# A change to a kernel

A Trainium2 kernel in raw Bass. Each change is traced through the code before it is run; then its result is given, and at the end why.

## The inputs

From the reference program:

~~~python
kernel_name = 'mk_hybrid_d1_jaxref_r8_8c02e3'
~~~

The reference program's inputs, by name, type and shape:

~~~text
L0_attn_a_x: float32 [8, 512, 128]
L0_attn_a_W_qkv: float32 [128, 384]
L0_attn_a_W_out: float32 [128, 128]
L0_attn_b_w_qkv: float32 [384, 128]
L0_attn_b_w_ky: float32 [128, 128]
L0_attn_b_w_proj: float32 [128, 128]
L0_ffn_sg_w: float32 [256, 128]
L0_ffn_su_w: float32 [256, 128]
L0_ffn_sd_w: float32 [128, 256]
L0_ffn_router_w: float32 [8, 128]
L0_ffn_routing_bias: float32 [8]
L0_ffn_wg: float32 [8, 256, 128]
L0_ffn_wu: float32 [8, 256, 128]
L0_ffn_wd: float32 [8, 128, 256]
~~~

## The kernel

This version passes the check below. Parts that the changes do not touch are left out, as marked.

~~~python
from contextlib import ExitStack
import numpy as np
import concourse.bass as bass
from concourse import mybir
F32 = mybir.dt.float32
F32R = mybir.dt.float32r
I32 = mybir.dt.int32
ALU = mybir.AluOpType
ACT = mybir.ActivationFunctionType
AX = mybir.AxisListType
B, T, D = 8, 512, 128
H, HD = 16, 8
TT = T // 128
# ... lines 14 to 25 left out
CHUNKS_1, CHUNKS_2 = (4, 4), (3, 3, 2)
MOST = TT * max(*CHUNKS_1, *CHUNKS_2)
# ... lines 28 to 52 left out
    tables["before"] = np.tile(np.tril(np.ones((ROUTED, ROUTED)), -1).reshape(1, -1), (128, 1))
# ... lines 54 to 63 left out
def build(nc, x_in, ins, out):
    ctx = ExitStack()
    with ctx:
        def sb(name, shape, dtype=F32):
            return ctx.enter_context(nc.sbuf_tensor(name, shape, dtype))
        def sem(name):
            return ctx.enter_context(nc.semaphore(name))
# ... lines 71 to 73 left out
        x_res = sb("x_res", [128, (B + 2) * TT * D])
        const = {k: sb(k, [128, w], F32R if k == "earlier" else F32) for k, w in CONSTANTS.items() if not k.startswith("rope")}
        w = {k: sb(k, [128, n]) for k, n in WEIGHTS.items()}
        ident = const["identity"]
        stats = sb("stats", [128, TT, 6])
        mean_var = sb("mean_var", [128, TT, 2])
        var_eps = sb("var_eps", [128, TT])
        neg_half = sb("neg_half", [128, TT])
        rstd = sb("rstd", [128, TT])
        x_hat = sb("x_hat", [128, TT, D])
        xT = sb("xT", [128, T])
# ... lines 85 to 87 left out
        def signals(engine, prefix, passed=1.0, **steps):
            made = [(sem(f"{prefix}_{name}"), k) for name, k in steps.items()]
# ... lines 90 to 94 left out
        stacks = sb("stacks", [128, 4 * GROUPS * T], F32R)
        ring_a = sb("ring_a", [128, 12 * T])
        ring_b = sb("ring_b", [128, 12 * T])
        r_rows = sb("r_rows", [128, 8 * T])
        values = sb("values", [128, 2, TT, H, OW])
        eps_once, eps_twice = sb("eps_once", [128, 1]), sb("eps_twice", [128, 1])
        kv_bd = ring_b[:, 8 * T:8 * T + D + H]
        oT = sb("oT", [128, T])
        o_tok = sb("o_tok", [128, TT, D])
# ... lines 104 to 107 left out
        loaded_x = [sem(f"loaded_x{n}") for n in range(4)]
        loaded_first, loaded = sem("loaded_first"), sem("loaded")
        setup, set_zero, set_values = sem("setup"), sem("set_zero"), sem("set_values")
# ... lines 111 to 113 left out
        class Norm:
            def __init__(self, name, used, used_count, used_before=0):
# ... lines 116 to 121 left out
                self.go = sem(f"{name}_go")
# ... lines 123 to 205 left out
        def a_tensor_step(pe, b):
# ... lines 207 to 214 left out
            if 1 <= b - AHEAD - 1 <= ffn_1.early:
                ffn_1.tensor_logits(pe, b - AHEAD - 1)
# ... lines 217 to 223 left out
            if b == 8:
                ffn_1.tensor_ranks(pe, 0)
            if b < B:
                a_project_q(pe, b + 1)
            if 1 <= b - AHEAD <= ffn_1.early:
                ffn_1.turn(pe, b - AHEAD)
# ... lines 230 to 274 left out
        def a_vector_step(v, b):
            if 1 <= b - AHEAD <= ffn_1.early:
                ffn_1.vector_bias(v, b - AHEAD)
# ... lines 278 to 284 left out
            if 1 <= b - AHEAD - 1 <= ffn_1.early:
                ffn_1.vector_logits_of(v, b - AHEAD - 1)
# ... lines 287 to 290 left out
            if b == 7:
                ffn_1.vector_first(v, 0)
            if b == 8:
                ffn_1.vector_gates(v, 0)
                ffn_1.vector_pages(v, 0)
                ffn_1.vector_rows(v, 0)
# ... lines 297 to 300 left out
            if 1 <= b - AHEAD <= ffn_1.early:
                ffn_1.vector_low(v, b - AHEAD)
# ... lines 303 to 306 left out
            if 1 <= b - AHEAD + 1 <= ffn_1.early:
                ffn_1.vector_stats(v, b - AHEAD + 1)
            if b == 7:
                ffn_1.vector_second(v, 0)
            if b == 8:
                ffn_1.vector_stats(v, ffn_1.first_late)
                ffn_1.vector_experts(v, 0)
# ... lines 314 to 329 left out
        def a_scalar_step(a, b):
# ... lines 331 to 336 left out
            if 1 <= b - AHEAD <= ffn_1.early:
                ffn_1.scalar_hat(a, b - AHEAD)
            if b <= B:
                a_exponential(a, b, 1)
            if b == 7:
                ffn_1.scalar_exp(a, 0)
            if 1 <= b - AHEAD <= ffn_1.early:
                ffn_1.scalar_parts(a, b - AHEAD)
            if b > 1:
                a_copy_output(a, b)
            if b < B:
                a_exponential(a, b + 1, 0)
        def attn_a_scalar(a):
            na.scalar_copy(a, 1, 7)
            a_exponential(a, 1, 0)
            for b in A_STEPS:
                a_scalar_step(a, b)
        def attn_a_pool(p):
            na.pool_rstd(p, 1)
            nc.gpsimd.memset(x_res[:, B * TT * D:], 0.0).then_inc(set_zero, 1)
            na.pool_rstd(p, 2)
            for b in range(1, B + 1):
                if b + 2 <= B:
                    na.pool_rstd(p, b + 2)
                if 1 <= b - AHEAD + 1 <= ffn_1.early:
                    ffn_1.pool_rstd(p, b - AHEAD + 1)
                if b == 4:
                    p.wait_ge(loaded, 16 * len(rest_loads))
                    nc.gpsimd.tensor_copy(const["earlier"][:], earlier_room).then_inc(split_low, 1)
                if b in (5, 6):
                    g = b - 5
                    whole, high, low = w["w_expert"][:, g * INNER:(g + 1) * INNER], w_shared[:, g, 0, :], w_shared[:, g, 1, :]
                    nc.gpsimd.tensor_copy(high, whole).then_inc(split_high, 1)
                    p.wait_ge(split_high, g + 1)
                    nc.gpsimd.tensor_tensor(low, whole, high.bitcast(F32), ALU.subtract).then_inc(split_low, 1)
# ... lines 372 to 377 stand in the diff
        w_shared = sb("w_shared", [128, 2, 2, INNER], F32R)
        x_rows = r_rows[:].rearrange("p (r t n) -> p r t n", r=B, t=TT)
        fetched = r_rows[:].rearrange("p (r a t n) -> p r a t n", r=4, a=2, t=TT)
        slot_rows = ring_a[:, 0:4 * T].rearrange("p (r s n) -> p r s n", r=4, s=4)
        x_turned = ring_a[:, 4 * T:6 * T].rearrange("p (r n) -> p r n", r=2)
        y_out = sb("y_out", [128, 2, 4, 128])
        silu_out = ring_b[:, 0:2 * T].rearrange("p (r n) -> p r n", r=2)
        hidden = ring_b[:, 4 * T:12 * T].rearrange("p (r n) -> p r n", r=8)
        hidden_turned = ring_b[:, 2 * T:4 * T].rearrange("p (r n) -> p r n", r=2)
        parts = sb("parts", [128, 2, 2, T], F32R)
        f_stats, f_mean_var = sb("f_stats", [128, TT, 6]), sb("f_mean_var", [128, TT, 2])
        f_var_eps, f_rstd, f_nbias, nbias = (sb(k, [128, TT]) for k in ("f_var_eps", "f_rstd", "f_nbias", "nbias"))
        chosen = sb("chosen", [128, MOST * ROUTED], F32R)
        rows_of = sb("rows_of", [128, 2, B * TT], I32)
        gate = sb("gate", [128, 2, B * TT])
        table = sb("table", [1, 2, PAGES], I32)
        by_expert = lambda ap: ap.rearrange("p (t e) -> p t e", e=ROUTED)
        logit_room, passed_room = spare(ROUTED * B * TT), spare(ROUTED * MOST)
        work_room = spare(5 * ROUTED * MOST)
        route_room, picked_room = work_room[:, 0:3 * ROUTED * MOST], work_room[:, 3 * ROUTED * MOST:]
        reached = work_room[0:1, 0:PAGES * ROUTED].rearrange("p (s e) -> p s e", s=PAGES)
        best_room, choice_room = spare(6 * MOST), spare(2 * ROUTED * MOST)
        above_room, place_room, row_f_room = spare(ROUTED * MOST), spare(ROUTED * MOST), spare(2 * MOST)
        sums_room = picked_room[:, 0:2 * ROUTED * ROUTED].rearrange("p (f a e) -> p f a e", f=2, a=ROUTED)
        pages_new, pages_before, pages_end = (spare(2 * ROUTED).rearrange("p (f e) -> p f e", f=2) for _ in range(3))
        over, ahead, limit, room_left, next_row, next_free, opened = (spare(ROUTED) for _ in range(7))
        page_expert, passed_all = spare(PAGES)[0:1], spare(PAGES)[0:1]
        PRODUCTS = ((0, 0), (0, 1), (1, 0))
        CHOSEN, GATED = 14, 18
        PAGED = {"first": 29, "middle": 25, "last": 25}
        RANKS_READ = {"first": 33, "middle": 36, "last": 28}
        ROWS = {"first": 37, "middle": 32, "last": 32}
        SOON_TABLE = 45
        LINKS = {"first": 49, "middle": 42, "last": 38}
        LEAD_STEPS = 12
        SCALAR_LEAD = {1: -11, 2: -10, 4: -7, 6: -6, 8: -5, 10: -4, 11: -1}
        VECTOR_LEAD = {0: -12, 5: -3, 6: -6, 8: -5, 9: -2, 10: -4}
        TENSOR_LEAD = {3: -8, 5: -7, 7: -6, 9: -5}
        class NothingFollows:
            takes_rest = False
            def tensor_step(self, pe, n):
                pass
            def scalar_step(self, a, n):
                pass
            def vector_step(self, v, n):
                pass
            def pool_step(self, p, n):
                pass
        rows_back = [sem(f"rows_back{k}") for k in range(4)]
        x_loaded = [sem(f"x_loaded{k}") for k in range(4)]
        y_stored = [sem(f"y_stored{k}") for k in range(2)]
        class Experts:
            def __init__(self, name, previous, chunks, shared_first, shared_after, adds_after, led=False):
                self.previous, self.led, self.chunks = previous, led, chunks
                self.shared_first, self.shared_after, self.adds_after = shared_first, shared_after, adds_after
                self.following = NothingFollows()
                self.all_pairs, self.all_quads = (PAGES + 1) // 2, (PAGES + 3) // 4
# ... lines 435 to 440 stand in the diff
                (self.turned, self.logits, self.ranks, self.gate_up, self.quad_turned, self.h_turned, self.down,
                 self.shared_y) = (sem(f"{name}_{k}") for k in (
                     "turned", "logits", "ranks", "gate_up", "quad_turned", "h_turned", "down", "shared_y"))
                (self.hat, self.xT_ready, self.x_high, self.exp_ready, self.silu, self.quad_copied, self.h_copied,
                 self.quad_out) = (sem(f"{name}_{k}") for k in (
                     "hat", "xT_ready", "x_high", "exp_ready", "silu", "quad_copied", "h_copied", "quad_out"))
                (self.stats_done, self.mean_done, self.var_ready, self.bias_ready, self.x_low, self.logit_ready, self.chain,
                 self.hidden, self.shared_x, self.first_x, self.x) = (sem(f"{name}_{k}") for k in (
                     "stats_done", "mean_done", "var_ready", "bias_ready", "x_low", "logit_ready", "chain", "hidden",
                     "shared_x", "first_x", "x"))
                self.rstd_ready, self.sent_soon, self.sent = (sem(f"{name}_{k}") for k in ("rstd_ready", "sent_soon", "sent"))
                self.quads_earlier = previous.all_quads if led else 0
                self.batches_earlier = B if led else 0
                self.columns = {}
                self.items, self.down_bank, self.turn_bank_order = self.orders()
            def orders(self):
                items = [("shared", b, c) for b in self.shared_first for c in range(IC)]
                down = [("shared", b) for b in self.shared_first]
                late_turn = lambda n: [("turn", self.batch_turned(n))] if self.first_late <= self.batch_turned(n) <= B else []
                turns = [user for n in range(self.offset) for user in late_turn(n)] + [("quad", 0)]
                for j in range(self.all_pairs):
                    items.append(("pair", j))
                    if j > 1 and j % 2 == 0:
                        down.append(("quad", j // 2 - 1))
                    if j % 2 == 0 and j // 2 + 1 < self.all_quads:
                        turns.append(("quad", j // 2 + 1))
                    for b in self.shared_after.get(j, ()):
                        items += [("shared", b, c) for c in range(IC)]
                        down.append(("shared", b))
                    turns += late_turn(j + self.offset)
                down.append(("quad", self.all_quads - 1))
                return items, down, turns
            def batch_turned(self, n):
                return n + self.first_late - 1
            def wait_batch(self, eng, b):
                eng.wait_ge(self.x, b)
            def first_of(self, c):
                return 1 + sum(self.chunks[:c])
            def last_of(self, c):
                return sum(self.chunks[:c + 1])
            def chunk_ending(self, b):
                return [c for c in range(len(self.chunks)) if b <= self.last_of(c)][0]
            def tiles(self, c):
                return TT * self.chunks[c]
            def own(self, c):
                return slice((self.first_of(c) - 1) * TT, self.last_of(c) * TT)
            def kind(self, c):
                return "first" if c == 0 else "last" if c == len(self.chunks) - 1 else "middle"
# ... lines 489 to 492 left out
            def turn_room(self, b):
                return bank((0 if self.led else 4) if self.is_early(b) else 6)
            def logit_bank(self, b):
                return psum[:, (1 if self.led else 4) if self.is_early(b) else 7, 0:TT * ROUTED]
            def rank_room(self, c, first, last):
                return psum[:, 7 if c == len(self.chunks) - 1 else 4, (MOST + first) * ROUTED:(MOST + last) * ROUTED]
            def parts_of(self, b):
                at = 2 * T * (b - 1)
                if self.led and b in (5, 6):
                    return parts[:, b - 5]
                if self.led and b > 6:
                    at = 2 * T * (b - 3)
                return stacks[:, at:at + 2 * T].rearrange("p (a n) -> p a n", a=2)
            def turned_x(self, b):
                return x_rows[:, B - 1].rearrange("p t n -> p (t n)") if not self.led and self.is_early(b) else xT[:]
# ... lines 508 to 523 left out
            def wait_down_bank(self, pe, user):
                at = self.down_bank.index(user)
                if at == 0:
                    c = len(self.chunks) - 2
# ... lines 528 to 544 left out
            def turn(self, pe, b):
                pe.wait_ge(self.hat, TT * b)
                if self.is_early(b):
                    if b > 1:
                        pe.wait_ge(self.x_low, b - 1)
                        if not self.led:
# ... lines 551 to 556 left out
            def tensor_logits(self, pe, b):
                pe.wait_ge(loaded, 16 * len(rest_loads))
                pe.wait_ge(self.xT_ready, b)
                if not self.led and self.is_early(b):
# ... lines 561 to 567 left out
            def tensor_ranks(self, pe, c):
                pe.wait_ge(self.chain, self.chain_at(c, CHOSEN))
                pe.wait_ge(split_low, 1)
                earlier, ones = const["earlier"][:, 0:128], const["earlier"][:, 128:256]
                some = lambda first, last: chosen[:, first * ROUTED:last * ROUTED]
                gt = self.tiles(c)
                nc.tensor.matmul(self.rank_room(c, 0, gt), earlier, some(0, gt), start=True, stop=False, skip_group_check=True)
                for n in range(1, gt + 1):
                    mm = nc.tensor.matmul(self.rank_room(c, n, gt + 1), ones, some(0, gt + 1 - n), start=False, stop=n == gt,
                                          skip_group_check=True)
                mm.then_inc(self.ranks, 1)
            def shared_gate_up(self, pe, b, c):
# ... lines 580 to 584 left out
                elif k == 0 and self.led:
                    last = len(self.chunks) - 2
# ... lines 587 to 610 left out
            def pair_gate_up(self, pe, j):
# ... lines 612 to 616 left out
                if n == self.quads_soon:
                    pe.wait_ge(self.chain, self.chain_at(len(self.chunks) - 1, LINKS["last"]))
# ... lines 619 to 628 left out
            def pair_turn(self, pe, j):
                k = self.items.index(("pair", j))
                if j == 0:
                    self.previous.wait_done(pe)
# ... lines 633 to 637 left out
                        mm = nc.tensor.transpose(bank(5)[:, at:at + 128], hidden[:, k % 8, at:at + 128], ident[:])
                mm.then_inc(self.h_turned, 1)
            def pair_down(self, pe, j):
                pe.wait_ge(self.h_copied, j + 1)
                if j % 2 == 0:
                    self.wait_down_bank(pe, ("quad", j // 2))
                for m, i in enumerate(self.pair_slots(j)):
                    for c in range(IC):
                        at = (m * IC + c) * 128
                        mm = nc.tensor.matmul(tiles(bank(4))[:, i % 4, :], hidden_turned[:, j % 2, at:at + 128],
                                              w["w_expert"][:, bass.ds(self.columns[j][m] + (2 * INNER + c * D), D)],
                                              start=c == 0, stop=c == IC - 1)
                mm.then_inc(self.down, 1)
            def tensor_shared(self, pe, b):
                self.shared_gate_up(pe, b, 0)
                self.shared_gate_up(pe, b, 1)
                self.shared_down(pe, b)
            def lead_turn(self, pe, k):
                if 1 <= k - 1 <= self.early:
                    self.turn(pe, k - 1)
                if k in (9, 14):
                    self.tensor_ranks(pe, (9, 14).index(k))
            def lead_tensor(self, pe, k):
                if 1 <= k - 2 <= self.early:
                    self.tensor_logits(pe, k - 2)
                if k - 17 in self.shared_first:
                    self.tensor_shared(pe, k - 17)
            def late_tensor(self, pe, n):
                if self.first_late <= n + self.first_late - 2 <= B:
                    self.tensor_logits(pe, n + self.first_late - 2)
                if self.first_late <= self.batch_turned(n) <= B:
                    self.turn(pe, self.batch_turned(n))
            def tensor(self, pe):
                if self.led:
                    self.previous.wait_done(pe)
                else:
                    for n, b in enumerate(self.shared_first):
                        self.shared_gate_up(pe, b, 0)
                        if n > 0:
                            self.shared_down(pe, b - 1)
                        self.shared_gate_up(pe, b, 1)
                        self.late_tensor(pe, n)
                    self.shared_down(pe, self.shared_first[-1])
                self.quad_turn(pe, 0)
                for j in range(self.all_pairs):
                    self.pair_gate_up(pe, j)
                    if j + self.offset == self.scored + 1:
                        self.tensor_ranks(pe, len(self.chunks) - 1)
                    if j > 0:
                        self.pair_turn(pe, j - 1)
                    if j > 1:
                        self.pair_down(pe, j - 2)
                    if j % 2 == 0 and j // 2 + 1 < self.all_quads:
                        self.quad_turn(pe, j // 2 + 1)
                    for b in self.shared_after.get(j, ()):
                        self.tensor_shared(pe, b)
                    self.late_tensor(pe, j + self.offset)
                    if j - self.lead_from in TENSOR_LEAD:
                        self.following.tensor_step(pe, TENSOR_LEAD[j - self.lead_from])
                self.pair_down(pe, self.all_pairs - 2)
                self.pair_turn(pe, self.all_pairs - 1)
                self.pair_down(pe, self.all_pairs - 1)
                for n in range(self.all_pairs - self.lead_from, LEAD_STEPS):
                    if n in TENSOR_LEAD:
                        self.following.tensor_step(pe, TENSOR_LEAD[n])
            def scalar_hat(self, a, b):
                a.wait_ge(self.bias_ready, b)
                for t in range(TT):
                    nc.scalar.activation(x_rows[:, b - 1, t, :], xs(b, t), ACT.Identity, bias=f_nbias[:, t:t + 1],
                                         scale=f_rstd[:, t:t + 1]).then_inc(self.hat, 1)
            def scalar_parts(self, a, b):
                a.wait_ge(self.turned, b)
                a.wait_ge(self.logits, b - 1)
                nc.scalar.copy(self.turned_x(b), self.turn_room(b)).then_inc(self.xT_ready, 1)
                if self.led and b in (5, 6):
                    self.previous.wait_parts_stored(a)
                nc.scalar.copy(self.parts_of(b)[:, 0, :], self.turn_room(b)).then_inc(self.x_high, 1)
            def scalar_exp(self, a, c):
                first, last = self.first_of(c) - 1, self.last_of(c)
# ... lines 717 to 761 left out
            def lead_scalar(self, a, k):
# ... lines 763 to 768 left out
                if k - 17 in self.shared_first:
                    self.scalar_shared(a, k - 17)
            def late_scalar(self, a, n):
                if n == self.scored:
                    self.scalar_exp(a, len(self.chunks) - 1)
                if self.first_late + n <= B:
                    self.scalar_hat(a, self.first_late + n)
                if self.first_late <= self.batch_turned(n) <= B:
                    self.scalar_parts(a, self.batch_turned(n))
            def scalar(self, a):
                if not self.led:
                    for n, b in enumerate(self.shared_first):
                        self.scalar_shared(a, b)
                        self.late_scalar(a, n)
                self.quad_copy(a, 0)
                for j in range(self.all_pairs):
                    self.pair_silu(a, j)
                    if j > 0:
                        self.pair_copy(a, j - 1)
                    if j % 2 == 0 and j // 2 + 1 < self.all_quads:
                        self.quad_copy(a, j // 2 + 1)
                    if j % 2 == 1 and j > 2:
                        self.quad_evict(a, (j - 3) // 2)
                    if j % 2 == 0 and j > 3:
                        self.quad_store(a, (j - 4) // 2)
                    for b in self.shared_after.get(j, ()):
                        self.scalar_shared(a, b)
                    self.late_scalar(a, j + self.offset)
                    if j - self.lead_from in SCALAR_LEAD:
                        self.following.scalar_step(a, SCALAR_LEAD[j - self.lead_from])
                self.pair_copy(a, self.all_pairs - 1)
                self.quad_store(a, self.all_quads - 2)
                self.quad_evict(a, self.all_quads - 1)
                self.quad_store(a, self.all_quads - 1)
                for n in range(self.all_pairs - self.lead_from, LEAD_STEPS):
                    if n in SCALAR_LEAD:
                        self.following.scalar_step(a, SCALAR_LEAD[n])
            def pool_rstd(self, p, b):
                p.wait_ge(self.var_ready, b)
                nc.gpsimd.tensor_tensor(f_rstd[:], f_var_eps[:], neg_half[:], ALU.pow).then_inc(self.rstd_ready, 1)
            def send(self, p, c, first=0, last=None):
                if first == 0:
                    p.wait_ge(self.chain, self.chain_at(c, ROWS[self.kind(c)]))
                    if c == 0:
                        p.wait_ge(x_zeroed, 16)
                gt, at = self.tiles(c), self.own(c).start
                for k in range(first, 2 * gt if last is None else min(last, 2 * gt)):
                    n, t = divmod(k, gt)
# ... lines 817 to 822 stand in the diff
                    out=fetched[:, b % 4, n, t, :], out_offset=None,
                    in_=y_sorted[0:pages_of(self.last_of(self.chunk_ending(b))) * 128, :],
                    in_offset=bass.IndirectOffsetOnAxis(ap=rows_of[:, n, at:at + 1], axis=0)
                    ).then_inc(rows_back[b % 4], 16)
            def wait_fetch(self, p, b):
                c = self.chunk_ending(b)
# ... lines 829 to 835 stand in the diff
                if b > 4:
                    p.wait_ge(self.x, b - 4)
            def fetch(self, p, b):
                self.wait_fetch(p, b)
# ... lines 840 to 847 stand in the diff
                    self.wait_fetch(p, b)
                self.fetch_tile(p, b, k // TT, k % TT)
            def lead_pool(self, p, k):
                if 1 <= k + 1 <= self.early:
                    self.pool_rstd(p, k + 1)
                if k == 15:
                    self.pool_rstd(p, self.first_late)
                if 11 <= k < 19:
                    self.send(p, 0, 3 * (k - 11), 3 * (k - 10))
                if 19 <= k:
                    self.send(p, 1, 3 * (k - 19), 3 * (k - 18))
            def pool(self, p):
                if self.led:
                    self.send(p, 1, 3 * (2 * DUS + 3 - 19))
# ... lines 862 to 868 stand in the diff
                    nc.gpsimd.memset(values[:], 0.0).then_inc(set_values, 1)
# ... lines 870 to 876 stand in the diff
                    sp.wait_ge(a_feat, 2 * (B + 1))
                for n in range(self.all_quads):
                    first, many = self.quad_slots(n)
                    if n == 0:
                        sp.wait_ge(self.sent_soon, 16 * 2 * self.tiles(0))
                    if n == self.quads_soon:
                        sp.wait_ge(self.sent, 16 * 2 * (TT * B - self.tiles(0)))
                    if n > 3:
                        sp.wait_ge(self.quad_turned, n - 3)
                    sp.dma_start(slot_rows[:, n % 4, 0:many, :],
                                 x_sorted[first * 128:(first + many) * 128, :].rearrange("(s p) d -> p s d", p=128)
                                 ).then_inc(x_loaded[n % 4], 16)
            def vector_stats(self, v, b):
                self.previous.wait_batch(v, b)
                for t in range(TT):
                    nc.vector.bn_stats(f_stats[:, t, :], xs(b, t)).then_inc(self.stats_done, 1)
                v.wait_ge(self.stats_done, TT * b)
                v.wait_ge(self.hat, TT * (b - 1))
                for t in range(TT):
                    nc.vector.bn_aggr(f_mean_var[:, t, :], f_stats[:, t, :]).then_inc(self.mean_done, 1)
                v.wait_ge(self.mean_done, TT * b)
                nc.vector.tensor_scalar(f_var_eps[:], f_mean_var[:, :, 1], LN_EPS, None, ALU.add).then_inc(self.var_ready, 1)
            def vector_bias(self, v, b):
                v.wait_ge(self.rstd_ready, b)
                nc.vector.scalar_tensor_tensor(f_nbias[:], f_mean_var[:, :, 0], -1.0, f_rstd[:], ALU.mult, ALU.mult
                                               ).then_inc(self.bias_ready, 1)
            def vector_low(self, v, b):
                v.wait_ge(self.x_high, b)
                part = self.parts_of(b)
                nc.vector.tensor_tensor(part[:, 1, :], self.turn_room(b), part[:, 0, :].bitcast(F32), ALU.subtract
                                        ).then_inc(self.x_low, 1)
            def rooms(self, c):
                gt = self.tiles(c)
                of = lambda room, n, k: room[:, n * MOST * k:n * MOST * k + gt * k]
                route = [by_expert(of(route_room, n, ROUTED)) for n in range(3)]
# ... lines 912 to 1114 left out
            def add_routed(self, v, b):
                v.wait_ge(rows_back[b % 4], 16 * 2 * TT * ((self.batches_earlier + b - 1) // 4 + 1))
                v.wait_ge(self.shared_x, self.shared_count(b))
                for n in range(2):
                    for t in range(TT):
                        at = (b - 1) * TT + t
                        ins = nc.vector.scalar_tensor_tensor(xs(b, t), fetched[:, b % 4, n, t, :], gate[:, n, at:at + 1],
                                                             xs(b, t), ALU.mult, ALU.add)
                        if n == 0:
                            ins.then_inc(self.first_x, 1)
                    if n == 0:
                        v.wait_ge(self.first_x, TT * b)
                ins.then_inc(self.x, 1)
            def lead_vector(self, v, k):
# ... lines 1129 to 1145 left out
                if k == 14:
                    self.vector_stats(v, self.first_late)
                if k in (11, 16):
                    self.vector_experts(v, (11, 16).index(k))
                if k - 17 in self.shared_first:
                    self.vector_shared(v, k - 17)
            def late_logits(self, v, n):
                b = n + self.first_late - 3
                if self.first_late <= b <= B:
                    self.vector_logits_of(v, b)
            def late_vector(self, v, n):
                last = len(self.chunks) - 1
                if self.first_late <= self.batch_turned(n) <= B:
                    self.vector_low(v, self.batch_turned(n))
                if self.first_late + n + 1 <= B:
                    self.vector_stats(v, self.first_late + n + 1)
                if n == self.scored:
                    self.vector_first(v, last)
                    self.vector_second(v, last)
                if n == self.scored + 1:
# ... lines 1166 to 1168 left out
                if n == self.scored + 2:
                    self.vector_experts(v, last)
            def vector(self, v):
                late = self.first_late
                if not self.led:
                    for n, b in enumerate(self.shared_first):
# ... lines 1175 to 1182 left out
                    self.add_shared(v, self.shared_first[-1])
                for j in range(self.all_pairs):
# ... lines 1185 to 1190 left out
                    for b in self.shared_after.get(j, ()):
# ... lines 1192 to 1194 left out
                    for b in self.adds_after.get(j, ()):
                        self.add_routed(v, b)
# ... lines 1197 to 1201 left out
                if not self.following.takes_rest:
                    for b in range(1, B + 1):
                        if not any(b in some for some in self.adds_after.values()):
                            self.add_routed(v, b)
# ... lines 1206 to 1222 left out
        v_tok = sb("v_tok", [128, 2, TT, D])
        delta = sb("delta", [128, T])
# ... lines 1225 to 1254 left out
        class LogAttention:
            takes_rest = True
            def __init__(self, previous):
                self.previous, self.following = previous, None
                self.all_quads = previous.all_quads
                self.made, self.a_score, self.sums, self.b_score, self.weighted = (
                    sem(f"b_{k}") for k in ("made", "a_score", "sums", "b_score", "weighted"))
                (self.hat, self.xT_ready, self.v_tok, self.high, self.exp, self.ln, self.agg_read, self.r_ready, self.delta_link,
                 self.d_log, self.d_ready) = (sem(f"b_{k}") for k in (
                     "hat", "xT_ready", "v_tok", "high", "exp", "ln", "agg_read", "r_ready", "delta_link", "d_log", "d_ready"))
                (self.stats_done, self.mean_done, self.var_ready, self.bias_ready, self.low, self.clip, self.abs,
                 self.q_ready, self.v_ready, self.corrected, self.emptied, self.o_ready, self.x) = (sem(f"b_{k}") for k in (
                     "stats_done", "mean_done", "var_ready", "bias_ready", "low", "clip", "abs", "q_ready", "v_ready",
                     "corrected", "emptied", "o_ready", "x"))
                self.rstd_ready, self.mask_a, self.mask_b = (sem(f"b_{k}") for k in ("rstd_ready", "mask_a", "mask_b"))
                self.stored = sem("b_stored")
                self.loaded_a = [sem(f"b_loaded_a{k}") for k in range(2)]
                self.loaded_b = [sem(f"b_loaded_b{k}") for k in range(2)]
# ... lines 1273 to 1514 left out
            def vector_stats(self, v, b):
                self.previous.wait_batch(v, b + 1)
# ... lines 1517 to 1574 left out
                nc.vector.tensor_tensor(oT[:], bank(5), delta_v, ALU.add).then_inc(self.emptied, 1)
            def divide(self, v, b):
                v.wait_ge(self.d_ready, b + 1)
                v.wait_ge(self.emptied, 2 * b + 2)
                nc.vector.tensor_tensor(oT[:], oT[:], d_buf[:], ALU.mult).then_inc(self.o_ready, 1)
            def add_output(self, v, b):
                self.wait_made(v, "y", b)
                nc.vector.tensor_tensor(xs(b + 1, 0, TT), bank(7), xs(b + 1, 0, TT), ALU.add).then_inc(self.x, 1)
            def vector_step(self, v, n):
                (a, i), m = divmod(n, DUS), n - DUS - LAG
                in_a, in_b = 0 <= n < STEPS_A, 0 <= m < STEPS_A
                if i == 8 and 0 <= a - 2 < B:
                    self.empty(v, a - 2)
                if in_b:
                    self.abs_scores(v, m, 0)
                if 0 <= n - 1 < STEPS_A:
                    self.clip_exps(v, n - 1, 1)
                if in_b:
                    self.abs_scores(v, m, 1)
                if i == 8 and 0 <= a < B:
                    self.copy_values(v, a)
                if i == 2 and 0 <= a - 1 < B:
                    self.split_low(v, "qr", a - 1)
                if i == 2 and 0 <= a - 3 < B:
                    self.add_output(v, a - 3)
                if i in (4, 5, 6) and 0 <= a + 1 < B:
                    self.split_low(v, ("q", "ky", "k")[i - 4], a + 1)
                if i == 8 and 0 <= a + 2 < B:
                    self.vector_bias(v, a + 2)
                if in_a:
                    self.clip_exps(v, n, 0)
                if i == 1 and 0 <= a - 1 < B:
                    self.scale_q(v, a - 1)
                if i == 7 and 0 <= a + 2 < B:
                    self.vector_stats(v, a + 2)
                if i == 9 and 0 <= a - 2 < B:
# ... lines 1611 to 1618 stand in the diff
                for n in range(STEPS_A + 2 * DUS + 3):
                    self.vector_step(v, n)
            def mask(self, p, room, i):
                columns = [column for _, kb, column, q0, _ in PIECES[i] if q0 == kb * 128]
                if columns == [0, 256]:
                    parts_of = [bass.AP(room.tensor, room.offset, [room.ap[0], [256, 8], [1, 128]])]
                else:
                    parts_of = [bass.AP(room.tensor, room.offset + c, [room.ap[0], [T, 4], [1, 128]]) for c in columns]
                for part in parts_of:
                    ins = nc.gpsimd.affine_select(out=part, in_=part, pattern=[[0, part.ap[1][1]], [1, 128]],
                                                  compare_op=ALU.is_ge, fill=0.0, base=0, channel_multiplier=-1)
                return ins
            def pool_step(self, p, n):
                (a, i), m = divmod(n, DUS), n - DUS - LAG
                if i == 8 and 0 <= a + 2 < B:
                    p.wait_ge(self.var_ready, a + 3)
                    nc.gpsimd.tensor_tensor(rstd[:], var_eps[:], neg_half[:], ALU.pow).then_inc(self.rstd_ready, 1)
                if 0 <= m - 1 < STEPS_A:
                    p.wait_ge(self.ln, 2 * m)
                    self.mask(p, ring[:, (m - 1) % RING], (m - 1) % DUS).then_inc(self.mask_b, 1)
                if 0 <= n - 1 < STEPS_A:
                    p.wait_ge(self.clip, 2 * n)
                    self.mask(p, exps[:, (n - 1) % RING], (n - 1) % DUS).then_inc(self.mask_a, 1)
                if n >= 1:
                    self.previous.late_fetch(p, n - 1)
                if 0 <= n - STEPS_A:
                    self.following.lead_pool(p, n - STEPS_A)
            def pool(self, p):
                for n in range(STEPS_A + 2 * DUS + 3):
                    self.pool_step(p, n)
            def store_split(self, sp, name, b):
                u = SPLITS.index((name, b))
                sp.wait_ge(self.low, u + 1)
                sp.wait_ge(self.stored, 64 * u)
                into = dram_stack[name][b % 3].rearrange("(g r d) n -> r g d n", r=PARTS, d=HD)
# ... lines 1654 to 1661 left out
                if b > 0:
                    sp.wait_ge(self.a_score, 2 * (DUS * (b - 1) + 5 * (p + 1)))
                for s in (2 * p, 2 * p + 1):
                    self.load_stack(sp, "q", b, s, self.loaded_a[p])
                    self.load_stack(sp, "ky", b, s, self.loaded_a[p])
            def wait_b_read(self, sp, b, p):
                if b > 0:
                    sp.wait_ge(self.abs, 2 * (DUS * (b - 1) + 5 * (p + 1)))
            def sync(self, sp):
                for a in range(-1, B + 1):
                    b = a - 1
                    if 0 <= a < B:
                        self.load_a(sp, a, 1)
                    if b >= 0:
                        self.wait_b_read(sp, b, 0)
                        sp.wait_ge(self.stored, 64 * (SPLITS.index(("k", b)) + 1))
                        for s in range(2):
                            self.load_stack(sp, "k", b, s, self.loaded_b[0])
                        self.store_split(sp, "qr", b)
                        sp.wait_ge(self.stored, 64 * (SPLITS.index(("qr", b)) + 1))
                        for s in range(2):
                            self.load_stack(sp, "qr", b, s, self.loaded_b[0])
                    if a + 1 < B:
                        self.store_split(sp, "q", a + 1)
                        self.store_split(sp, "ky", a + 1)
                        sp.wait_ge(self.stored, 64 * (SPLITS.index(("ky", a + 1)) + 1))
                        self.load_a(sp, a + 1, 0)
                        self.store_split(sp, "k", a + 1)
                    if b >= 0:
                        self.wait_b_read(sp, b, 1)
                        for s in range(2, 4):
                            self.load_stack(sp, "k", b, s, self.loaded_b[1])
                            self.load_stack(sp, "qr", b, s, self.loaded_b[1])
        class AttentionDone:
            def wait_batch(self, eng, b):
# ... lines 1697 to 1708 stand in the diff
        @block.sync
        def _(s):
            def load(name, signal):
                dst = {"rope_q": ring_b[:, 0:2 * T], "rope_k": ring_b[:, 2 * T:2 * T + 2 * TT * D],
                       "earlier": earlier_room}.get(name)
                if dst is None:
                    dst = (const[name] if name in const else w[name])[:]
                s.dma_start(dst, ins[name]).then_inc(signal, 16)
            for n in range(B):
                if n == 1:
                    for name in first_loads:
                        load(name, loaded_first)
                s.dma_start(tiles(x_res[:, n * TT * D:(n + 1) * TT * D]),
                            x_in[n * T:(n + 1) * T, :].rearrange("(t p) d -> p t d", p=128)
                            ).then_inc(loaded_x[min(n, 3)], 16)
            for name in rest_loads:
                load(name, loaded)
            s.wait_ge(set_zero, 1)
            zeros = x_res[:, B * TT * D:B * TT * D + D].unsqueeze(1).broadcast_to([128, PAGES, D])
            s.dma_start(x_sorted.rearrange("(s p) d -> p s d", p=128), zeros).then_inc(x_zeroed, 16)
            ffn_1.sync(s)
            log_attn.sync(s)
            ffn_2.sync(s)
            for b in range(1, B + 1):
                target = out[(b - 1) * T:b * T, :].rearrange("(t p) d -> p t d", p=128)
                ffn_2.wait_batch(s, b)
                s.dma_start(target, tiles(xs(b, 0, TT))).then_inc(stored, 16)
            s.wait_ge(stored, 16 * B)
        @block.gpsimd
        def _(p):
            start(p, "pool")
            nc.gpsimd.memset(neg_half[:], -0.5).then_inc(setup, 1)
            nc.gpsimd.memset(v_ones[:, :, :, D:D + 1], 1.0).then_inc(setup, 1)
            nc.gpsimd.memset(eps_once[:], EPS).then_inc(setup, 1)
            nc.gpsimd.memset(eps_twice[:], 2 * EPS).then_inc(setup, 1)
            p.wait_ge(setup, SETUP)
            attn_a_pool(p)
            ffn_1.pool(p)
# ... lines 1747 to 1749 left out
        def _(v):
            start(v, "vector")
            attn_a_vector(v)
            ffn_1.vector(v)
# ... lines 1754 to 1756 left out
        def _(a):
# ... lines 1758 to 1760 left out
            ffn_1.scalar(a)
# ... lines 1762 to 1764 left out
        def _(pe):
# ... lines 1766 to 1770 left out
            ffn_1.tensor(pe)
# ... lines 1772 to 1808 left out
~~~

## The check

Each version is built for the chip and then run in the instruction-level simulator with its race detector on. The run must end, and the outputs must be finite and agree with the reference within bounds. A version can fail by a data race, a semaphore race, a deadlock, NaN or inf, wrong values, a read of memory that it has not written, or a refusal by the build. The simulator fills memory that was never written with NaN and refuses most reads of bytes that still belong to an earlier tile.

## Change 1, to the kernel above

~~~diff
--- before.py
+++ after.py
@@ -372,6 +372,11 @@
             ffn_1.send(p, 0, 0, 20)
             ffn_1.pool_rstd(p, ffn_1.first_late)
             ffn_1.send(p, 0, 20)
+        pause_room, paused, pauses = sb("pause_room", [128, 384]), sem("paused"), [0]
+        def pause(p):
+            pauses[0] += 1
+            nc.gpsimd.memset(pause_room[:], 0.0).then_inc(paused, 1)
+            p.wait_ge(paused, pauses[0])
         split_high, split_low, x_zeroed = sem("split_high"), sem("split_low"), sem("x_zeroed")
         x_sorted = nc.dram_tensor("x_sorted", (PAGES * 128, D), F32, kind="Internal").ap()
         y_sorted = nc.dram_tensor("y_sorted", (PAGES * 128, D), F32, kind="Internal").ap()
@@ -435,6 +440,7 @@
                 self.early = B - chunks[-1]
                 self.first_late = self.early + 1
                 self.quads_soon = (2 * chunks[0] * TT - ROUTED + 1) // 4
+                self.first_in_rest = 7 if led else 4
                 self.offset = 0 if led else len(shared_first)
                 self.scored = B - self.first_late + 3
                 self.lead_from = self.all_pairs - 9
@@ -817,6 +823,7 @@
                     nc.gpsimd.indirect_dma_start(
                         out=x_sorted, out_offset=bass.IndirectOffsetOnAxis(ap=rows_of[:, n, at + t:at + t + 1], axis=0),
                         in_=x_rows[:, (at + t) // TT, t % TT, :], in_offset=None).then_inc(self.sent_soon if c == 0 else self.sent, 16)
+                    pause(p)
             def fetch_tile(self, p, b, n, t):
                 at = (b - 1) * TT + t
                 nc.gpsimd.indirect_dma_start(
@@ -829,7 +836,7 @@
                 if b == 1:
                     p.wait_ge(self.sent_soon, 16 * 2 * self.tiles(0))
                     p.wait_ge(self.sent, 16 * 2 * (TT * B - self.tiles(0)))
-                if b == self.first_of(c):
+                if b in (self.first_of(c), self.first_in_rest):
                     quads = self.quads_earlier + (pages_of(self.last_of(c)) + 3) // 4
                     for k in range(2):
                         p.wait_ge(y_stored[k], 16 * ((quads + 1 - k) // 2))
@@ -840,8 +847,10 @@
                 for n in range(2):
                     for t in range(TT):
                         self.fetch_tile(p, b, n, t)
+                        if b <= 4:
+                            pause(p)
             def late_fetch(self, p, k):
-                b, k = self.first_late + k // (2 * TT), k % (2 * TT)
+                b, k = self.first_in_rest + k // (2 * TT), k % (2 * TT)
                 if b > B:
                     return
                 if k == 0:
@@ -862,7 +871,7 @@
                 for b in range(self.first_late + 1, B + 1):
                     self.pool_rstd(p, b)
                 self.send(p, len(self.chunks) - 1)
-                for b in range(1, self.first_late):
+                for b in range(1, self.first_in_rest):
                     self.fetch(p, b)
                 if self.following.takes_rest:
                     p.wait_ge(a_sum, B + 1)
@@ -870,7 +879,7 @@
                     self.following.pool_step(p, -12)
                     self.following.pool_step(p, -2)
                 else:
-                    for b in range(self.first_late, B + 1):
+                    for b in range(self.first_in_rest, B + 1):
                         self.fetch(p, b)
             def sync(self, sp):
                 if not self.led:
@@ -1611,8 +1620,8 @@
                     self.divide(v, a - 2)
                 if i == 9 and 0 <= a - 1 < B:
                     self.correct(v, a - 1)
-                if i == 0 and self.previous.first_late <= self.previous.first_late - 1 + a <= B:
-                    self.previous.add_routed(v, self.previous.first_late - 1 + a)
+                if i == 0 and self.previous.first_in_rest <= self.previous.first_in_rest - 1 + a <= B:
+                    self.previous.add_routed(v, self.previous.first_in_rest - 1 + a)
                 if 0 <= n - STEPS_A:
                     self.following.lead_vector(v, n - STEPS_A)
             def vector(self, v):
@@ -1697,12 +1706,12 @@
                 eng.wait_ge(a_x, b + 1)
             def wait_done(self, eng):
                 self.wait_batch(eng, B)
-        ffn_1 = Experts("f1", AttentionDone(), CHUNKS_1, shared_first=(1, 2, 3),
-                        shared_after={3: (4,), 7: (5,), 9: (6,), 29: (7,), 31: (8,)}, adds_after={26: (1,), 29: (2,), 31: (3,), 34: (4,)})
+        ffn_1 = Experts("f1", AttentionDone(), CHUNKS_1, shared_first=tuple(range(1, B + 1)),
+                        shared_after={}, adds_after={26: (1,), 29: (2,), 33: (3,)})
         log_attn = LogAttention(ffn_1)
         ffn_2 = Experts("f2", log_attn, CHUNKS_2, shared_first=(1, 2, 3),
                         shared_after={1: (4,), 3: (5,), 5: (6,), 29: (7,), 33: (8,)},
-                        adds_after={23: (1,), 25: (2,), 28: (3,), 34: (4,)}, led=True)
+                        adds_after={23: (1,), 27: (2,), 30: (3,), 34: (4,)}, led=True)
         ffn_1.following, log_attn.following = log_attn, ffn_2
         stored = sem("stored")
         block = ctx.enter_context(nc.Block())
~~~

### Trace

1. The hunks in order.
 - Pool pacing: a new SBUF buffer `pause_room` [128, 384], semaphore `paused`, and a Python counter `pauses`. `pause(p)` is a memset with an increment, then a wait.
 - `Experts.__init__`: `first_in_rest` = 7 if led, else 4.
 - `send`: one `pause` after each scatter.
 - `wait_fetch`: the `y_stored` waits also run at `b == first_in_rest`.
 - `fetch`: a pause after each tile for b <= 4. `late_fetch`: starts at `first_in_rest`.
 - `pool`: both fetch ranges are split at `first_in_rest`.
 - `LogAttention.vector_step`: `add_routed` starts at `first_in_rest`.
 - Constructors: ffn_1 gets `shared_first=(1..8)`, empty `shared_after`, and adds of 1, 2, 3. ffn_2 moves the adds of batches 2 and 3. `offset` for ffn_1 depends on `len(shared_first)`.

2. `pause`. The k-th call issues `memset(pause_room[:], 0.0).then_inc(paused, 1)` and then `p.wait_ge(paused, k)`. Only Pool increments the semaphore, and each call waits for its own completion before the next memset, so two memsets never overlap. Can the count drift? `pauses[0]` advances at trace time in the order in which Pool's code is emitted, and every call emits both lines. The memset writes 1.5 KiB per partition in SBUF, which is legal for GpSimd, and nothing reads it. The added space is 1536 bytes per partition; the full sum cannot be formed because `spare` and `GROUPS` are left out. The name `pause` is bound before the engine bodies run under `@block.gpsimd`. This closes.

3. Fetch split for ffn_1. `CHUNKS_1` = (4, 4), so `early` = 4 and `first_late` = 5. `pool` now fetches b = 1, 2, 3. `late_fetch(p, n - 1)` gives b = 4 for n = 1..8, b = 5 for n = 9..16, and b = 8 for n = 33..40. Are the sorted results of batch 4 stored before its fetch? `wait_fetch(p, 4)` is called at k == 0, and `4 in (1, 4)` holds, so the `y_stored` waits for chunk 0 run. Batch 5 equals `first_of(1)`, so it waits for chunk 1. Slot reuse: b = 4 uses `fetched[:, 0]`, and b = 8 uses it again after `p.wait_ge(self.x, 4)`. This closes.

4. Routed adds. ffn_1's `vector` adds 1, 2 and 3, and its remainder loop is skipped because `LogAttention.takes_rest` is True. In `vector_step` at i == 0, a = 1 gives b = 4 and a = 5 gives b = 8, so every batch is added once, in order. Does any wait for x come too early on the same queue? `vector_stats(v, a + 2)` at i == 7 waits for batch a + 3. At a = 1 that is batch 4, added at i == 0 of the same a. At a = 5 it is batch 8, also added at i == 0. At a = 0 it is batch 3, added in ffn_1's own loop. This closes.

5. ffn_2. `CHUNKS_2` = (3, 3, 2) gives `first_late` = 7, equal to its `first_in_rest`, so its fetch split is unchanged. The adds of 1, 2, 3 and 4 keep their order, and 5..8 come from the remainder loop. Its `offset` stays 0.

6. ffn_1's schedule with the new `shared_first`. `self.offset = 0 if led else len(shared_first)` was 3 and is now 8. `self.scored = B - self.first_late + 3` = 8 - 5 + 3 = 6. The step number n is 0..7 in the shared loop and j + 8 in the pair loop.
 - Turns: `batch_turned(n)` = n + 4, so batches 5..8 turn at n = 1..4.
 - Logits: b = n + 3, so batches 5..8 are scored at n = 2..5.
 - `late_scalar` calls `scalar_exp(a, 1)` at n == 6, now inside the shared loop, which calls `late_scalar(a, n)` for n = 0..7.
 - `shared_gate_up(8)` comes at n = 7, after the turn of batch 8 at n = 4.
 These positions are all reached.

7. Ranks of the last chunk. Where does TensorE issue `tensor_ranks(pe, 1)` for ffn_1? `tensor_ranks` for ffn_1 is called at `b == 8` in `a_tensor_step` with c = 0. In `Experts.tensor` the only call is in the pair loop:
 `if j + self.offset == self.scored + 1: self.tensor_ranks(pe, len(self.chunks) - 1)`.
 Before the change this was j + 3 == 7, met at j = 4. Now it is j + 8 == 7, which needs j = -1. At j = 0 the left side is 8, at j = 1 it is 9, and it only grows. The condition is never true.

8. Could the shared loop make up for it? Its body is `shared_gate_up`, `shared_down`, `shared_gate_up`, `late_tensor(pe, n)`. `late_tensor` is printed in full and holds only `tensor_logits` and `turn`. `lead_turn` calls `tensor_ranks` for k in (9, 14), but on `following`, which belongs to ffn_2 by way of `log_attn`. So ffn_1's `ranks` semaphore receives one increment, from chunk 0, and the rank matmuls of chunk 1 do not exist.

9. What depends on them? Vector runs `vector_first` and `vector_second` for the last chunk at n = 6 and its next routing steps at n == scored + 1 = 7. The lines that wait on `self.ranks` (within 912 to 1114) are left out. `mm.then_inc(self.ranks, 1)` is the only producer signal of the rank matmul, and the cross-engine read of its PSUM result likely waits for that signal, with a target of 2 for the second chunk. On that footing VectorE stops there. Its instructions are in one in-order queue, so `chain` never reaches `chain_at(1, ROWS["last"])`.

10. Consequences of that stop. Pool's `self.send(p, 1)` begins with `p.wait_ge(self.chain, self.chain_at(c, ROWS[self.kind(c)]))` and blocks. `self.sent` stays 0, so sync blocks at `n == self.quads_soon` on `self.sent`, and TensorE blocks in `pair_gate_up` at the chain wait for `LINKS["last"]`. No engine has another source for the missing increment. Could TensorE reach the ranks later, past the block? No, since the pair loop emits no such call at any j. If no wait guarded the rank read, the result would instead be stale PSUM and wrong rows, which is the weaker alternative.

11. The remaining place is the item order. `orders()` now lists 16 shared items and 8 shared downs ahead of the pairs, and `tensor` issues `shared_gate_up(b, 0)`, `shared_down(b - 1)`, `shared_gate_up(b, 1)` in the same sequence. The ring of 8 `hidden` slots is reused at items 8..15, whose guards are in left-out lines. Nothing printed shows a fault there, and nothing there adds ranks.

12. Weighing. The pacing, fetch and add moves close. The skipped `tensor_ranks(pe, 1)` follows from arithmetic on constants and holds on every schedule. The forecast is a hang, with VectorE waiting for an increment of `ranks` that no instruction makes and Pool, sync and TensorE waiting behind it. Wrong values are a distant second.

Verdict before the run: it deadlocks (chance of passing: 3 in 100).

### Result

The version deadlocked.

~~~text
DeadlockException: Deadlock detected!
simulate(): machine quiescent with 18 timeline(s) still parked — deadlock:
  core 0 I-2971: parked on SemWait { wait: SyncWait { sync_type: semaphore, id: 152, ant_name: Some("f1_ranks"), wait_mode: sem_ge_imm, wait_value: Some(2), wait_reg: None }, receive_overhead_ns: 7 }
  core 0 I-5277: parked on SemWait { wait: SyncWait { sync_type: semaphore, id: 155, ant_name: Some("f1_h_turned"), wait_mode: sem_ge_imm, wait_value: Some(1), wait_reg: None }, receive_overhead_ns: 8 }
  core 0 I-755: parked on SemWait { wait: SyncWait { sync_type: semaphore, id: 172, ant_name: Some("f1_chain"), wait_mode: sem_ge_imm, wait_value: Some(81), wait_reg: None }, receive_overhead_ns: 8 }
[cut]
~~~

## Trying a fix

Steps 7 and 9 of the trace found this fault. I-2971 is parked on `f1_ranks` at 2, and chunk 1's rank matmuls have no call at any `j`. `shared_first` set it off by raising `offset` to 8. The call must come at step 7 of the shared loop. The message is cut.

~~~diff
--- before.py
+++ after.py
@@ -683,4 +683,6 @@
                             self.shared_down(pe, b - 1)
                         self.shared_gate_up(pe, b, 1)
+                        if n == self.scored + 1:
+                            self.tensor_ranks(pe, len(self.chunks) - 1)
                         self.late_tensor(pe, n)
                     self.shared_down(pe, self.shared_first[-1])
~~~

For ffn_1, n reaches 7 = `scored` + 1 once, so `ranks` reaches 2. The matmuls wait for `CHOSEN`, which VectorE's step 6 should supply, and they follow both gate-up items of batch 8, so no cycle is visible. ffn_2 keeps its call at j = 5. No space is added. The risk is a second fault in the left-out guards, in the reuse of `hidden` or in the earlier routing, hidden until now by the deadlock; that is less likely than a pass. Chance of passing: 80 in 100.

The patched version passed the check.

The run confirms that the missing call was the fault and shows no second one; the patched version was not run on a chip. The patch cures the fault and keeps every part of the change. TensorE now waits for `CHOSEN` ahead of `shared_down` of batch 8. The remark that VectorE's step 6 supplies that count rests partly on left-out lines. Moving the test from the pair loop to the head of `late_tensor` would be another way, untested; if the pair loop kept its test as well, ffn_2 would issue the call twice.

## Why change 1 failed

A wait for 2 needs two increments, and each `tensor_ranks` call makes one; this comes from the code and the message. Before the change, j + 3 == 7 was met at j = 4, inside the loop that holds the test, so chunk 1 had its call. A chip would be harmed too: the Trainium skill's page on debugging hangs lists unsatisfiable semaphore waits as a usual cause of a hang.

The trace in hindsight. The forecast was right, and by the true cause. Steps 7 and 8 decided it. Step 9 inferred the wait and its target from left-out lines, and the message confirms both.

Step 10 says "TensorE blocks in `pair_gate_up` at the chain wait for `LINKS["last"]`". The message shows `f1_h_turned` still short of 1, so `pair_turn(pe, 0)` never finished. TensorE likely stopped there, at j = 1, for want of VectorE's `hidden`; the waits are left out. The place where sync stops is likewise not shown. Step 11 left the `hidden` ring guards open; the patched version's pass raises no simulator objection to them.

To carry over. When a change alters the length of a prologue that offsets a later loop's counter, evaluate every `==` test on the shifted counter, and check that each step is still issued, in the prologue or in the loop, on every engine that takes part.
